# A change to a kernel

A Trainium2 kernel in raw Bass. Each change is traced through the code before it is run; then its result is given, and at the end why.

## The inputs

From the reference program:

~~~python
kernel_name = 'mk_vit_tower_d1_tok_img4096_r4_6351e1'
~~~

The reference program's inputs, by name, type and shape:

~~~text
x: float32 [32, 128, 64, 2]
L0_tok_log_dt: float32 [128]
L0_tok_B: float32 [128, 64, 2]
L0_tok_inv_A_real: float32 [128, 64]
L0_tok_A_imag: float32 [128, 64]
L0_attn_weight: float32 [1024, 1024]
L0_attn_bias: float32 [1024]
L0_ffn_W: float32 [1024, 1024]
L0_ffn_b: float32 [1024]
L0_ffn_A: float32 [4, 8, 1024]
L0_ffn_Bm: float32 [4, 1024, 8]
L0_ffn_Wr: float32 [4, 1024]
~~~

## The kernel

This version passes the check below. Parts that the changes do not touch are left out, as marked.

~~~python
from contextlib import ExitStack
from math import factorial, log, pi
import concourse.bass as bass
from concourse import mybir
F32 = mybir.dt.float32
F32R = mybir.dt.float32r
F16 = mybir.dt.float16
BF16 = mybir.dt.bfloat16
U32 = mybir.dt.uint32
ALU = mybir.AluOpType
ACT = mybir.ActivationFunctionType
AX = mybir.AxisListType
P = 128
C, H, N = 32, 128, 64
L = 1024
# ... lines 16 to 18 left out
KB = L // P
HT = 8
TT = HT * C
TILES = H // HT
SUB = TT // P
HS = P // C
KL = 3 * ER + 2
HALF = L // 2
# ... lines 27 to 33 left out
TURN_HI = 0.15915493667125702
TURN_LO = 1 / (2 * pi) - TURN_HI
LN2 = log(2)
LN2_HI = 0.693359375
LN2_LO = LN2 - LN2_HI
EXPS = 14
# ... lines 40 to 51 stand in the diff
        return
    engine.wait_ge(semaphore, value)
def program(nc, x, log_dt, B, inv_A_real, A_imag, attn_w, attn_b, ffn_w, ffn_b, lora_a, lora_b,
            gate_w, out):
    with ExitStack() as ctx:
        def sb(name, shape, dt=F32):
            return ctx.enter_context(nc.sbuf_tensor(name, shape, dt))
        def sem(name):
            return ctx.enter_context(nc.semaphore(name))
        wa_hi = sb("wa_hi", [P, KB, L], F16)
        wa_lo = sb("wa_lo", [P, KB, L], F16)
        wf_hi = sb("wf_hi", [P, KB, L], F16)
        wf_lo = sb("wf_lo", [P, KB, L], F16)
        wg = sb("wg", [P, KB, 2, G], F16)
        lb = sb("lb", [KL, L], F32R)
        ident = sb("ident", [P, P])
# ... lines 68 to 77 left out
        bias_bc = sb("bias_bc", [P, L])
        bias_stat = sb("bias_stat", [P, 4])
        top = sb("top", [P, 2, 2])
        power = sb("power", [P, 2])
        scale = sb("scale", [P, 2])
# ... lines 83 to 90 left out
        y = sb("y", [P, L])
        x1_tok = sb("x1_tok", [P, L])
        x1 = sb("x1", [P, L])
        h_tok = sb("h_tok", [P, SUB, L])
        h2_tok = sb("h2_tok", [P, SUB, L])
        xn = sb("xn", [P, L])
        x2 = sb("x2", [P, SUB, L])
        result = sb("result", [P, SUB, L])
        junk = sb("junk", [P, L], BF16)
        stat_1 = sb("stat_1", [P, 8])
        stat_2 = sb("stat_2", [P, 8])
# ... lines 102 to 106 left out
        params = sb("params", [P, 1280])
        spare = sb("spare", [P, L])
        stage = sb("stage", [P, KB, L])
        wg_hi, wg_lo = wg[:, :, 0, :], wg[:, :, 1, :]
        proj = params[:, 1100:1100 + G]
        turn, u = turn_u[:, 0, :, :], turn_u[:, 1, :, :]
        x2_tok = stage[:, 0, :]
        def by_token(buffer, part):
            return buffer.bitcast(F16).rearrange("p (s l) -> p s l", s=2)[:, part, :]
        def x1_part(part, first=False):
            return (x2[:, 1, :] if first else x1[:, :]).bitcast(F16).rearrange("p (s k t) -> p s k t", s=2, k=KB)[:, part, :, :]
        def x2_part(i, part):
            return x2[:, i, :].bitcast(F16).rearrange("p (s k t) -> p s k t", s=2, k=KB)[:, part, :, :]
        ps_g1 = ctx.enter_context(nc.psum_tensor("ps_g1", [P, 2, HALF], F32))
        ps_g2 = ctx.enter_context(nc.psum_tensor("ps_g2", [P, 2, HALF], F32))
        ps_a = ctx.enter_context(nc.psum_tensor("ps_a", [P, 2, HALF], F32))
        ps_x = ctx.enter_context(nc.psum_tensor("ps_x", [P, HALF], F32))
        ps_p = ctx.enter_context(nc.psum_tensor("ps_p", [P, HALF], F32))
        def whole(ps):
            return ps[:, :, :].rearrange("p a b -> p (a b)")
# ... lines 127 to 129 left out
        s_bias_act = sem("attn_bias_summed")
        s_bias_dve = sem("attn_bias_mean_ready")
        s_fill = sem("fills_ready")
        s_pre_act = sem("prologue_act_done")
        s_pre_dve = sem("prologue_dve_done")
        s_pre_pe = sem("prologue_pe_done")
        s_q = sem("q_copied")
        s_wload = [sem(f"weight_block_loaded_{n}") for n in range(2 * KB)]
        s_wg = sem("lora_a_loaded")
        s_wgn = sem("lora_a_loaded_for_norm")
# ... lines 140 to 148 stand in the diff
        s_wg_t = sem("lora_a_transposed")
        s_wg_hi = sem("lora_a_hi_done")
        s_wg_lo = sem("lora_a_lo_done")
        s_lb = sem("lora_b_loaded")
        s_lbn = sem("lora_b_split")
        s_lbt = sem("lora_b_transposed")
# ... lines 155 to 170 left out
        s_ssq1, s_ssq2 = sem("square_sum1_ready"), sem("square_sum2_ready")
        s_log1, s_log2 = sem("log_var1_ready"), sem("log_var2_ready")
        s_y1, s_y2 = sem("rstd_guess1_ready"), sem("rstd_guess2_ready")
# ... lines 174 to 177 left out
        s_x1, s_x2 = sem("x1_transposed"), sem("x2_transposed")
        s_g1 = sem("attn_product_done")
# ... lines 180 to 190 left out
        x_rows = x.rearrange("c h n r -> h c (n r)")
        out_rows = out.rearrange("c h l -> h c l")
        attn_rows = attn_w.rearrange("(j p) i -> j p i", p=P)
        ffn_rows = ffn_w.rearrange("(j p) i -> j p i", p=P)
        attn_slots = [h2_tok[:, 0, :], h2_tok[:, 1, :], xn[:, :], x2[:, 0, :], x2[:, 1, :], result[:, 0, :],
                      result[:, 1, :], spare[:, :]]
# ... lines 197 to 213 stand in the diff
            return SPLITS.index(n) + 1
        def low_done(n):
            return LOWS.index(n) + 1
        area = {"y": y[:, :], "x1_tok": x1_tok[:, :], "params": params[:, :], "x1": x1[:, :],
                "m": m[:, :, :, :].rearrange("p a b c -> p (a b c)"),
                "h_tok": h_tok[:, :, :].rearrange("p a b -> p (a b)"),
# ... lines 220 to 231 left out
        exps = scratch("params", 2 + 5 * N)
# ... lines 233 to 237 left out
        exp_k = scratch("params", 1 + N)
        zr, zt, zi, zk = (scratch("params", 2, N), scratch("params", 2, N), scratch("params", N),
                          scratch("params", N))
        th, ex = scratch("params", N), scratch("params", N)
        den, k1, k2 = scratch("params", N), scratch("params", N), scratch("params", N)
# ... lines 243 to 245 left out
        ph, ph_k = scratch("x1_tok", NA, N), scratch("x1", NA, N)
# ... lines 247 to 252 left out
        lbm = params[:, 0:KB * ER].rearrange("p (a b) -> p a b", b=ER)
        lbn = params[:, KB * ER:KB * (ER + KL)].bitcast(F32R).rearrange("p (a b) -> p a b", b=KL)
        lbb = params[:, KB * (ER + KL):KB * (ER + KL + 1)]
# ... lines 256 to 263 left out
        def _(sp):
# ... lines 265 to 267 left out
            def load_x(T):
                at_least(sp, s_xt, T)
                for i in range(SUB):
                    for twice in range(2):
                        sp.dma_start(x_raw[:, i, twice, :], x_rows[columns(T, i), :, :]).then_inc(s_x, 16)
            def turn_weights(first, end):
                for n in range(first, end):
                    for part in range(2):
                        if part == 0:
                            sp.wait_ge(s_whi, high_done(n))
# ... lines 278 to 284 stand in the diff
                    sp.wait_ge(s_wt, 5)
                else:
                    at_least(sp, s_g1, 2 * t + i)
                sp.wait_ge(s_hi1, 2 * t + i + 1)
                sp.dma_start_transpose(x1_part(0, first), by_token(x1_tok[:, :], 0)).then_inc(s_x1, 16)
                sp.wait_ge(s_lo1, 2 * t + i + 1)
                sp.dma_start_transpose(x1_part(1, first), by_token(x1_tok[:, :], 1)).then_inc(s_x1, 16)
            def turn_x2(t, i):
                if (t, i) == (0, 1):
                    sp.wait_ge(s_g1, 2)
                at_least(sp, s_g2, 2 * t + i - 1)
                sp.wait_ge(s_hi2, 2 * t + i + 1)
                sp.dma_start_transpose(x2_part(i, 0), by_token(x2_tok, 0)).then_inc(s_x2, 16)
                sp.wait_ge(s_lo2, 2 * t + i + 1)
                sp.dma_start_transpose(x2_part(i, 1), by_token(x2_tok, 1)).then_inc(s_x2, 16)
            def store(t, i):
                sp.wait_ge(s_result, 2 * t + i + 1)
                for q in range(HS):
                    sp.dma_start(out_rows[HT * t + HS * i + q, :, :], result[q * C:(q + 1) * C, i, :])\
# ... lines 304 to 310 left out
            sp.dma_start(bias_bc[:, :], attn_b.unsqueeze(0).broadcast_to((P, L))).then_inc(s_bias, 16)
# ... lines 312 to 315 left out
            sp.wait_ge(s_pre_pe, 2)
            for j in range(KB):
                sp.dma_start(lbm[:, j, :].rearrange("p (e r) -> p e r", e=E),
                             lora_b[:, j * P:(j + 1) * P, :].rearrange("e p r -> p e r")).then_inc(s_lb, 16)
            sp.dma_start(lbb, ffn_b.rearrange("(j p) -> p j", p=P),
                         allow_slow_non_contiguous=True).then_inc(s_lb, 16)
# ... lines 322 to 334 stand in the diff
            for t in range(1, TILES):
                for i in range(SUB):
                    store(t - 1, i)
                    if i == 0 and t + 2 < TILES:
                        load_x(t + 2)
                    if (t, i) != (TILES - 1, 1):
                        turn_x1(*after(t, i))
# ... lines 342 to 344 left out
            for o in range(2):
                sp.wait_ge(s_result_last, o + 1)
                for q in range(HS if o == 0 else 2):
                    sp.dma_start(out_rows[HT * t + HS + q, :, o * HALF:(o + 1) * HALF],
                                 result[q * C:(q + 1) * C, 1, o * HALF:(o + 1) * HALF]).then_inc(s_out[1], 16)
# ... lines 350 to 352 left out
        def _(pe):
            def turn_x(T):
                pe.wait_ge(s_x, 64 * T + 64)
                at_least(pe, s_xt_sb, T)
                for part in range(2):
                    for i in range(SUB):
                        rows = x_raw[:, i, :, :].rearrange("p d (n r) -> p r (d n)", r=2)[:, part, :]
                        mm = pe.transpose(ps_x[:, part * TT + i * P:part * TT + (i + 1) * P], rows,
                                          ident[:, :])
                mm.then_inc(s_xt, 1)
            def s4(T, i):
# ... lines 364 to 371 left out
                at_least(pe, s_xn1, 2 * T + i)
# ... lines 373 to 380 left out
            def attn_part(t, i, ks, halves=(0, 1), ps=ps_g1):
                for k in ks:
                    for part, ws in ((0, wa_hi), (0, wa_lo), (1, wa_hi)):
                        for o in halves:
                            mm = pe.matmul(ps[:, o, :], x1_part(part, ps is ps_g2)[:, k, :], ws[:, k, o * HALF:(o + 1) * HALF],
                                           start=k == 0 and part == 0 and ws is wa_hi,
                                           stop=k == KB - 1 and part == 1)
                return mm
            def attn(t, i):
                pe.wait_ge(s_x1, 32 * (2 * t + i + 1))
                at_least(pe, s_h2, 2 * t + i)
                attn_part(t, i, range(KB)).then_inc(s_g1, 1)
            def add_squares(rows, ps, first, last):
                upper = rows.bitcast(BF16).rearrange("p (l s) -> p s l", s=2)[:, 1, :]
                for k in range(KB):
                    part = upper[:, k * P:(k + 1) * P]
                    mm = pe.matmul(ps, part, part, start=first and k == 0, stop=last and k == KB - 1)
                return mm
            def square_attn(first, end):
                for n in range(first, end):
                    pe.wait_ge(s_wload[n], 16)
                    mm = add_squares(raw_block(n), ps_g2[:, 0, 0:P], n == 0, n == KB - 1)
                if end == KB:
                    mm.then_inc(s_norm, 1)
            def square_ffn(first, end):
                for n in range(first, end):
                    pe.wait_ge(s_wload[n], 16)
                    add_squares(raw_block(n), ps_p[:, 0:P], n == KB, False)
            def square_lora_a():
# ... lines 410 to 416 stand in the diff
                mm.then_inc(s_wt, 1)
            def project(t, i):
                pe.wait_ge(s_x2, 32 * (2 * t + i + 1))
                at_least(pe, s_lora_sb, 2 * t + i)
                x2_hi, x2_lo = x2_part(i, 0), x2_part(i, 1)
                for k in range(KB):
                    pe.matmul(ps_p[:, 0:2 * G], x2_hi[:, k, :], wg[:, k, :, :].rearrange("p a b -> p (a b)"),
                              start=k == 0, stop=False)
                    mm = pe.matmul(ps_p[:, 0:G], x2_lo[:, k, :], wg_hi[:, k, :], start=False, stop=k == KB - 1)
                mm.then_inc(s_proj, 1)
            def ffn_part(t, i, ks, halves=(0, 1)):
                if 0 in ks:
                    at_least(pe, s_result, 2 * t + i)
                x2_hi, x2_lo = x2_part(i, 0), x2_part(i, 1)
                for k in ks:
                    for xs, ws in ((x2_hi, wf_hi), (x2_hi, wf_lo), (x2_lo, wf_hi)):
                        for o in halves:
                            pe.matmul(ps_g2[:, o, :], xs[:, k, :], ws[:, k, o * HALF:(o + 1) * HALF],
                                      start=k == 0 and xs is x2_hi and ws is wf_hi, stop=False)
            def turn_lora(t, i):
                pe.wait_ge(s_soft, 6 * (2 * t + i) + 6)
                pe.transpose(ps_p[0:KL, P:2 * P], lora_split[:, :].bitcast(F32), ident[:, :])\
                    .then_inc(s_lora_t, 1)
            def ffn_end(t, i):
                pe.wait_ge(s_lora_sb, 2 * t + i + 1)
                for o in range(2):
                    mm = pe.matmul(ps_g2[:, o, :], lora_t[:, :], lb[:, o * HALF:(o + 1) * HALF],
                                   start=False, stop=True)
                mm.then_inc(s_g2, 1)
            def turn_lora_a():
                pe.wait_ge(s_wg, 32)
                for k in range(KB):
                    mm = pe.transpose(ps_p[:, k * G:(k + 1) * G], wg_rows[:, k * P:(k + 1) * P], ident[0:G, 0:G])
                mm.then_inc(s_wg_t, 1)
            def turn_lora_b():
                pe.wait_ge(s_lbn, 3)
                pe.wait_ge(s_h2, 1)
                for o in range(2):
                    for j in range(4):
                        mm = pe.transpose(ps_g1[0:KL, o, j * P:(j + 1) * P], lbn[:, 4 * o + j, :].bitcast(F32),
                                          ident[:, :])
# ... lines 458 to 461 left out
            pe.transpose(ps_p[:, 0:P], zr.rearrange("p a b -> p (a b)"), ident[:, :]).then_inc(s_pre_pe, 1)
            pe.wait_ge(s_pre_dve, EXPS + 8)
            pe.transpose(ps_a[:, 0, 0:P], zt.rearrange("p a b -> p (a b)"), ident[:, :]).then_inc(s_pre_pe, 1)
# ... lines 465 to 467 left out
            for first, dst, ready in ((0, ps_g1, PRE - 1), (N, ps_a, PRE)):
                pe.wait_ge(s_pre_dve, ready)
                for a in range(KB):
                    mm = pe.transpose(dst[:, a // 4, (a % 4) * P:(a % 4 + 1) * P], qn[:, a, first:first + 2 * N],
                                      ident[:, :])
                mm.then_inc(s_pre_pe, 1)
            pe.wait_ge(s_q, 1)
            turn_weight(0)
# ... lines 476 to 478 left out
            pe.wait_ge(s_top, 1)
            turn_weight(1)
            pe.wait_ge(s_q, 2)
            s4(0, 0)
            square_ffn(KB + 2, 2 * KB)
            square_lora_a()
            pe.wait_ge(s_wlo, low_done(0))
# ... lines 486 to 509 stand in the diff
            pe.wait_ge(s_wg_lo, 1)
# ... lines 511 to 522 stand in the diff
            ffn_end(0, 0)
            def step(t, i):
                b = before(t, i)
                s4(*after(t, i))
                attn(t, i)
                project(*b)
                ffn_part(*b, range(0, 6))
# ... lines 530 to 546 left out
            for o in range(2):
                cols = slice(o * HALF, (o + 1) * HALF)
                for k in range(KB):
                    if (o, k) == (0, 6):
                        turn_lora(t, 1)
                    for part, ws in ((0, wf_hi), (0, wf_lo), (1, wf_hi)):
                        pe.matmul(ps_g1[:, o, :], x2_part(1, part)[:, k, :], ws[:, k, cols],
                                  start=k == 0 and part == 0 and ws is wf_hi, stop=False)
                pe.wait_ge(s_lora_sb, 2 * TILES)
                pe.matmul(ps_g1[:, o, :], lora_t[:, :], lb[:, cols], start=False, stop=True).then_inc(s_g2_last, 1)
        @block.scalar
        def _(act):
            def copy_x(T):
                act.wait_ge(s_xt, T + 1)
                at_least(act, s_terms, 4 * T)
                act.activation(x_t[:, :, :].rearrange("p a b -> p (a b)"), ps_x[:, :], ACT.Copy)\
                    .then_inc(s_xt_sb, 1)
            def phases(T):
                at_least(act, s_frac, T)
                for k in range(HT):
                    a = act.activation(phase[:, k, :], steps_b[:, :], ACT.Identity,
                                       scale=z_turn[:, bass.ds(T * HT + k, 1)], bias=quarter[:, :])
                a.then_inc(s_quarter, 1)
            def first_decays(half):
                for k in range(HS * half, HS * half + HS):
                    a = act.activation(decay[:, k, :], steps_b[:, :], ACT.Exp, scale=z_re[:, k:k + 1])
                a.then_inc((s_decay_0, s_decay)[half], 1)
            def decays(T):
                act.wait_ge(s_u, T)
                for k in range(HT):
                    a = act.activation(decay[:, k, :], steps_b[:, :], ACT.Exp,
                                       scale=z_re[:, bass.ds(T * HT + k, 1)])
                a.then_inc(s_decay, 1)
            def sines(T):
                act.wait_ge(s_frac, T + 1)
                act.activation(turn[:, :, :], turn[:, :, :], ACT.Sin, scale=-BELOW_TWO_PI).then_inc(s_sin, 1)
                act.preload_act_table_set("natural_log_exp_and_others")
            def square_1(T, i):
                act.wait_ge(s_nm1, 2 * T + i + 1)
                act.activation(junk[:, :], whole(ps_a), ACT.Square, bias=stat_1[:, 1:2],
                               accum_out=stat_1[:, 2:3]).then_inc(s_ssq1, 1)
            def square_2(t, i):
                act.wait_ge(s_nm2, 2 * t + i + 1)
                act.activation(junk[:, :], h2_tok[:, i, :], ACT.Square, bias=stat_2[:, 1:2],
                               accum_out=stat_2[:, 2:3]).then_inc(s_ssq2, 1)
            def rstd_guess(T, i, stat, ready, log, done):
                act.wait_ge(ready, 2 * T + i + 1)
                act.activation(stat[:, 3:4], stat[:, 2:3], ACT.Ln, bias=eps[:, :], scale=1 / L).then_inc(log, 1)
                act.wait_ge(log, 2 * T + i + 1)
                act.activation(stat[:, 4:5], stat[:, 3:4], ACT.Exp, scale=-0.5).then_inc(done, 1)
            def high_1(T, i):
                act.wait_ge(s_xn1, 2 * T + i + 1)
                at_least(act, s_x1, 32 * (2 * T + i))
                act.activation(by_token(x1_tok[:, :], 0), y[:, :], ACT.Copy).then_inc(s_hi1, 1)
            def high_2(t, i):
                act.wait_ge(s_xn2, 2 * t + i + 1)
                at_least(act, s_x2, 32 * (2 * t + i))
                act.activation(by_token(x2_tok, 0), xn[:, :], ACT.Copy).then_inc(s_hi2, 1)
            def gate_exp(t, i):
# ... lines 606 to 626 stand in the diff
            act.wait_ge(s_small, 64)
            act.wait_ge(s_pre_dve, EXPS + 1)
            act.activation(th, zr[:, 0, :], ACT.Tanh, scale=0.5).then_inc(s_pre_act, 1)
            act.activation(ex, zr[:, 0, :], ACT.Exp).then_inc(s_pre_act, 1)
            act.wait_ge(s_pre_pe, 1)
            act.activation(z_re[:, :], ps_p[:, 0:P], ACT.Copy).then_inc(s_pre_act, 1)
# ... lines 633 to 639 left out
            act.activation(sn, ph, ACT.Sin, scale=-BELOW_TWO_PI)
            act.wait_ge(s_pre_dve, EXPS + 13)
            act.activation(cs, ph_k, ACT.Sin, bias=half_pi[:, :], scale=-BELOW_TWO_PI).then_inc(s_pre_act, 1)
            act.wait_ge(s_pre_pe, 2)
            act.activation(z_turn[:, :], ps_a[:, 0, 0:P], ACT.Copy).then_inc(s_pre_act, 1)
            act.wait_ge(s_pre_act, 6)
            phases(0)
            copy_x(0)
# ... lines 648 to 684 stand in the diff
                           scale=scale[:, 1:2]).then_inc(s_wg_hi, 1)
            for o in range(2):
                act.wait_ge(s_lbt, o + 1)
                act.activation(lb[:, o * HALF:(o + 1) * HALF], ps_g1[0:KL, o, :], ACT.Copy).then_inc(s_lb_sb, 1)
            decays(1)
            sines(1)
            square_2(0, 1)
            rstd_guess(0, 1, stat_2, s_ssq2, s_log2, s_y2)
            gate_exp(0, 0)
            square_1(1, 0)
            rstd_guess(1, 0, stat_1, s_ssq1, s_log1, s_y1)
            high_1(1, 0)
            high_2(0, 1)
            def step(t, i, waves):
                n = after(t, i)
                square_1(*n)
                rstd_guess(*n, stat_1, s_ssq1, s_log1, s_y1)
# ... lines 702 to 704 left out
                square_2(t, i)
                rstd_guess(t, i, stat_2, s_ssq2, s_log2, s_y2)
                gate_exp(*before(t, i))
                high_2(t, i)
# ... lines 709 to 716 left out
            square_2(t, 1)
            rstd_guess(t, 1, stat_2, s_ssq2, s_log2, s_y2)
            gate_exp(t, 0)
            high_2(t, 1)
            gate_exp(t, 1)
            act.wait_ge(s_result_last, 2)
            for q in range(2, HS):
                act.dma_start(out_rows[HT * t + HS + q, :, HALF:L], result[q * C:(q + 1) * C, 1, HALF:L])\
                    .then_inc(s_out[1], 16)
        @block.gpsimd
        def _(pool):
            pool.memset(ident[:, :], 0.0).then_inc(s_wall, 1)
            pool.wait_ge(s_wall, 1)
            pool.affine_select(out=ident[:, :], in_=ident[:, :], compare_op=ALU.not_equal, fill=1.0, base=0,
# ... lines 731 to 735 left out
            def top_over_partitions(k):
                pool.wait_ge(s_top, k + 1)
# ... lines 738 to 742 left out
        def _(dve):
            done = [0]
            def link(op, *args, **kwargs):
                at_least(dve, s_pre_dve, done[0])
# ... lines 747 to 759 left out
            link(dve.tensor_scalar, exp_k, exp_k, MAGIC, None, ALU.subtract)
# ... lines 761 to 775 left out
            link(dve.tensor_scalar, zk, zk, MAGIC, None, ALU.subtract)
# ... lines 777 to 787 left out
            link(dve.tensor_scalar, ph_k, ph, MAGIC, MAGIC, ALU.add, ALU.subtract)
            tt(ph, ph_k, ph, ALU.subtract)
# ... lines 790 to 798 left out
            tt(k_re, k2, k1, ALU.subtract)
# ... lines 800 to 802 left out
            link(dve.scalar_tensor_tensor, out=k_im, in0=k1, scalar=-1.0, in1=k2, op0=ALU.mult, op1=ALU.subtract)
# ... lines 804 to 815 left out
            tt(g[:, 0, :], ga[:, 0, :], gb[:, 1, :], ALU.subtract)
            tt(g[:, 1, :], gb[:, 0, :], ga[:, 1, :], ALU.add)
            for dst, part in ((wa, 0), (wb, 1)):
                tt(dst.rearrange("p s a n -> p (s a) n"), w2.rearrange("p s a n -> p (s a) n"),
                   g[:, part:part + 1, :].broadcast_to((P, 2 * KB, N)), ALU.mult)
            tt(qn[:, :, 0:N], wa[:, 0, :, :], wb[:, 1, :, :], ALU.subtract)
            link(dve.scalar_tensor_tensor, out=qn[:, :, N:2 * N], in0=wa[:, 1, :, :], scalar=-1.0,
                                          in1=wb[:, 0, :, :], op0=ALU.mult, op1=ALU.subtract)
            tt(qn[:, :, 2 * N:3 * N], wb[:, 1, :, :], wa[:, 0, :, :], ALU.subtract)
            assert done[0] == PRE
            def round_turns(T):
                dve.wait_ge(s_quarter, T + 1)
                dve.tensor_scalar(turn[:, :, :], phase[:, :, :], MAGIC, MAGIC, ALU.add, ALU.subtract)\
                    .then_inc(s_round, 1)
                dve.wait_ge(s_round, T + 1)
                dve.tensor_tensor(turn[:, :, :], turn[:, :, :], phase[:, :, :], ALU.subtract).then_inc(s_frac, 1)
            def make_u(T):
                dve.wait_ge(s_sin, T + 1)
                dve.wait_ge(s_decay, T + 1)
                at_least(dve, s_s4, 2 * T)
                dve.tensor_tensor(u[:, :, :], decay[:, :, :], turn[:, :, :], ALU.mult).then_inc(s_u, 1)
            def make_first_u(half):
                heads = slice(HS * half, HS * half + HS)
                dve.wait_ge(s_sin, 1)
                dve.wait_ge((s_decay_0, s_decay)[half], 1)
                dve.tensor_tensor(u[:, heads, :], decay[:, heads, :], turn[:, heads, :], ALU.mult)\
                    .then_inc((s_u_0, s_u)[half], 1)
            def make_m(T, i):
                J = 2 * T + i
                dve.wait_ge(s_xt_sb, T + 1)
                at_least(dve, s_s4, J - 1)
                if isinstance(T, int):
                    at_least(dve, s_m, J - APART)
                    at_least(dve, s_s4, min(J, APART))
                for part, dst in enumerate((m[:, i, :, :], m_im[:, :, :])):
                    c = x_t[:, part, i * P:(i + 1) * P].rearrange("p (h c) -> p h c", h=HS)\
                        .unsqueeze(2).broadcast_to((P, HS, KB, C))
                    f = (q1, q2)[part][:, :, columns(T, i)].rearrange("p a h -> p h a")\
                        .unsqueeze(3).broadcast_to((P, HS, KB, C))
                    if isinstance(T, int) and J == 0:
                        dve.wait_ge(s_q, part + 1)
                    dve.tensor_tensor(dst.rearrange("p h (a c) -> p h a c", a=KB), c, f, ALU.mult)\
                        .then_inc(s_terms, 1)
                if isinstance(T, int) and 2 * T + i < APART:
                    return
                dve.wait_ge(s_terms, 2 * J + 2)
                dve.tensor_tensor(m[:, i, :, :], m[:, i, :, :], m_im[:, :, :], ALU.add).then_inc(s_m, 1)
            def keep_h(T, i):
                J = 2 * T + i
                dve.wait_ge(s_s4, J + 1)
                dve.scalar_tensor_tensor(out=h_tok[:, i, :], in0=whole(ps_a), scalar=1.0, in1=bias_bc[:, :],
                                         op0=ALU.mult, op1=ALU.add, accum_out=stat_1[:, 0:1]).then_inc(s_htok, 1)
                dve.wait_ge(s_htok, J + 1)
                dve.tensor_scalar(stat_1[:, 1:2], stat_1[:, 0:1], -1 / L, bias_stat[:, 3:4], ALU.mult, ALU.add)\
                    .then_inc(s_nm1, 1)
            def newton(J, stat, guess, step_done):
                dve.wait_ge(guess, J + 1)
                dve.tensor_scalar(stat[:, 5:6], stat[:, 2:3], 1 / L, EPS, ALU.mult, ALU.add).then_inc(step_done, 1)
# ... lines 874 to 882 left out
            def normalise_1(T, i):
                J = 2 * T + i
                newton(J, stat_1, s_y1, s_nw1)
                at_least(dve, s_lo1, J)
                dve.tensor_scalar(y[:, :], whole(ps_a), stat_1[:, 1:2], stat_1[:, 7:8],
                                  ALU.add, ALU.mult).then_inc(s_xn1, 1)
            def low_1(T, i):
                dve.wait_ge(s_hi1, 2 * T + i + 1)
                at_least(dve, s_x1, 32 * (2 * T + i))
                dve.tensor_tensor(by_token(x1_tok[:, :], 1), y[:, :], by_token(x1_tok[:, :], 0), ALU.subtract)\
                    .then_inc(s_lo1, 1)
            def keep_h2(t, i, ps=ps_g1):
                j = 2 * t + i
                dve.wait_ge(s_g1, j + 1)
                at_least(dve, s_result, j - 1)
                dve.scalar_tensor_tensor(out=h2_tok[:, i, :], in0=whole(ps), scalar=unscale[:, 0:1],
                                         in1=h_tok[:, i, :], op0=ALU.mult, op1=ALU.add,
                                         accum_out=stat_2[:, 0:1]).then_inc(s_h2, 1)
                dve.wait_ge(s_h2, j + 1)
                dve.tensor_scalar(stat_2[:, 1:2], stat_2[:, 0:1], -1 / L, None, ALU.mult).then_inc(s_nm2, 1)
            def normalise_2(t, i):
                j = 2 * t + i
                newton(j, stat_2, s_y2, s_nw2)
                at_least(dve, s_lo2, j)
                dve.tensor_scalar(xn[:, :], h2_tok[:, i, :], stat_2[:, 1:2], stat_2[:, 7:8], ALU.add, ALU.mult)\
                    .then_inc(s_xn2, 1)
            def low_2(t, i):
                dve.wait_ge(s_hi2, 2 * t + i + 1)
                at_least(dve, s_x2, 32 * (2 * t + i))
                dve.tensor_tensor(by_token(x2_tok, 1), xn[:, :], by_token(x2_tok, 0), ALU.subtract)\
                    .then_inc(s_lo2, 1)
            def gate_begin(t, i):
                k = 6 * (2 * t + i)
                dve.wait_ge(s_proj, 2 * t + i + 1)
                dve.tensor_copy(proj[:, :], ps_p[:, 0:G]).then_inc(s_proj_sum, 1)
                dve.wait_ge(s_proj_sum, 2 * (2 * t + i) + 1)
                dve.tensor_tensor(proj[:, :], proj[:, :], ps_p[:, G:2 * G], ALU.add).then_inc(s_proj_sum, 1)
# ... lines 920 to 924 left out
            def gate_end(t, i):
# ... lines 926 to 935 left out
                at_least(dve, s_lora_t, 2 * t + i)
# ... lines 937 to 939 left out
                dve.tensor_tensor(lora_split[:, 2 * ER:3 * ER], lora[:, :],
                                  lora_split[:, 0:ER].bitcast(F32), ALU.subtract).then_inc(s_soft, 1)
            def copy_lora(t, i):
                dve.wait_ge(s_lora_t, 2 * t + i + 1)
                at_least(dve, s_g2, 2 * t + i)
                dve.tensor_copy(lora_t[:, :], ps_p[0:KL, P:2 * P]).then_inc(s_lora_sb, 1)
            def finish(t, i):
                dve.wait_ge(s_g2, 2 * t + i + 1)
                at_least(dve, s_out[i], 64 * t)
                dve.scalar_tensor_tensor(out=result[:, i, :], in0=whole(ps_g2), scalar=unscale[:, 1:2],
# ... lines 950 to 956 stand in the diff
                dve.wait_ge(s_wall, k + 2)
                dve.tensor_scalar(pw, top[:, k, 1:2], 1e-30, None, ALU.max).then_inc(s_power, 1)
                dve.wait_ge(s_power, 5 * k + 1)
                dve.tensor_scalar(pw.bitcast(U32), pw.bitcast(U32), 1, EXPONENT, ALU.logical_shift_right,
                                  ALU.bitwise_and)\
                    .then_inc(s_power, 1)
                dve.wait_ge(s_power, 5 * k + 2)
                dve.reciprocal(sc, pw).then_inc(s_power, 1)
                dve.wait_ge(s_power, 5 * k + 3)
# ... lines 966 to 978 stand in the diff
                    dve.wait_ge(s_whi, high_done(n))
                    dve.scalar_tensor_tensor(out=ffn_split(n, 1), in0=raw_block(n), scalar=scale[:, 1:2],
                                             in1=ffn_split(n, 0), op0=ALU.mult, op1=ALU.subtract).then_inc(s_wlo, 1)
            def finish_last(o):
                cols = slice(o * HALF, (o + 1) * HALF)
                dve.wait_ge(s_g2_last, o + 1)
                at_least(dve, s_out[1], 64 * (TILES - 1))
                dve.scalar_tensor_tensor(out=result[:, 1, cols], in0=ps_g1[:, o, :], scalar=unscale[:, 1:2],
                                         in1=h2_tok[:, 1, cols], op0=ALU.mult, op1=ALU.add)\
                    .then_inc(s_result_last, 1)
            def split_lora_b():
                dve.wait_ge(s_lb, 16 * (KB + 1))
                dve.tensor_scalar(lbm, lbm, LORA_SCALE, None, ALU.mult)
                dve.tensor_scalar(lbb, lbb, bias_stat[:, 1:2], None, ALU.subtract).then_inc(s_lbn, 1)
                dve.wait_ge(s_lbn, 1)
                dve.tensor_copy(lbn[:, :, 0:ER], lbm)
                dve.tensor_copy(lbn[:, :, 2 * ER:3 * ER], lbm)
                dve.tensor_copy(lbn[:, :, KL - 2:KL - 1], lbb.unsqueeze(2)).then_inc(s_lbn, 1)
                dve.wait_ge(s_lbn, 2)
# ... lines 998 to 1034 stand in the diff
            ffn_lo(13)
            keep_h2(0, 0)
            ffn_lo(14)
            round_turns(1)
            normalise_2(0, 0)
            ffn_lo(15)
            low_2(0, 0)
            dve.wait_ge(s_wg_hi, 1)
            dve.scalar_tensor_tensor(out=wg_lo, in0=ps_p[:, 0:KB * G].rearrange("p (k o) -> p k o", o=G),
                                     scalar=scale[:, 1:2], in1=wg_hi, op0=ALU.mult, op1=ALU.subtract)\
                .then_inc(s_wg_lo, 1)
            make_m(1, 0)
            dve.wait_ge(s_wf_0, 32)
            keep_h2(0, 1, ps_g2)
            make_u(1)
            gate_begin(0, 0)
            gate_end(0, 0)
            keep_h(1, 0)
            normalise_2(0, 1)
# ... lines 1054 to 1056 left out
            make_m(1, 1)
            low_2(0, 1)
            def step(t, i, following, waves):
# ... lines 1060 to 1062 left out
                if following:
                    make_m(t + 1, i)
# ... lines 1065 to 1070 left out
                keep_h2(t, i)
                gate_begin(*b)
                normalise_2(t, i)
                gate_end(*b)
                low_2(t, i)
# ... lines 1076 to 1082 left out
            keep_h2(t, 1)
            gate_begin(t, 0)
            normalise_2(t, 1)
            gate_end(t, 0)
            low_2(t, 1)
# ... lines 1088 to 1096 left out
def kernel(**inputs):
# ... lines 1098 to 1106 left out
    args.append(nc.dram_tensor("out", (C, H, L), F32, kind="ExternalOutput").ap())
    program(nc, *args)
    result = run_bass_kernel_spmd(nc, [arrays], core_ids=[0])
    return result.results[0]["out"]
~~~

## The check

Each version is built for the chip and then run in the instruction-level simulator with its race detector on. The run must end, and the outputs must be finite and agree with the reference within bounds. A version can fail by a data race, a semaphore race, a deadlock, NaN or inf, wrong values, a read of memory that it has not written, or a refusal by the build. The simulator fills memory that was never written with NaN and refuses most reads of bytes that still belong to an earlier tile.

## Change 1, to the kernel above

~~~diff
--- before.py
+++ after.py
@@ -40,12 +40,13 @@
 NOT_SIGN = 0x7FFFFFFF
 EXPONENT = 0x7F800000
 ROOT = 2.0 ** 64
-SPLITS = (0, 1, 2, 3, 4, 5, 8, 6, 9, 7, 10, 11, 12, 13, 14, 15)
-LOWS = (0, 1, 2, 3, 4, 5, 8, 6, 7, 9, 10, 11, 12, 13, 14, 15)
+SPLITS = (0, 1, 2, 3, 4, 5, 6, 7, 8, 9, 11, 10, 12, 13, 14, 15)
+LOWS = (0, 1, 2, 3, 4, 5, 6, 7, 8, 9, 11, 10, 12, 13, 14, 15)
 BELOW_PI = 3.1415925
 BELOW_TWO_PI = 6.283185
 NA = KB + 2
 APART = 3
+TURNED = KB + 3
 PRE = EXPS + 40
 def at_least(engine, semaphore, value):
     if isinstance(value, int) and value <= 0:
@@ -140,9 +141,9 @@
         s_norm = sem("weight_squares_summed")
         s_top = sem("weight_top_over_blocks")
         s_wall = sem("weight_top_over_partitions")
-        s_wt = sem("attn_weight_block_transposed")
+        s_wt = sem("weight_block_transposed")
         s_wf_0 = sem("first_ffn_rows_transposed")
-        s_wf = [sem("ffn_weight_half_0_transposed"), sem("ffn_weight_half_1_transposed")]
+        s_wf = sem("other_ffn_rows_transposed")
         s_power = sem("weight_power_done")
         s_whi = sem("weight_hi_done")
         s_wlo = sem("weight_lo_done")
@@ -197,17 +198,17 @@
         wg_rows, wg_norm_rows = spare[0:G, :], x1[0:G, :]
         def raw_block(n):
             return attn_slots[n] if n < KB else stage[:, n - KB, :]
-        def attn_columns(n, part, ks):
-            return (wa_hi, wa_lo)[part][:, ks, n * P:(n + 1) * P]
-        def attn_pieces(n):
-            ps = (ps_g1, ps_g2, ps_g1, ps_g2, ps_g2, None, ps_g2, None)[n]
+        def split_columns(n, part, ks):
+            wide = (wa_hi, wa_lo)[part] if n < KB else (wf_hi, wf_lo)[part]
+            return wide[:, ks, n % KB * P:(n % KB + 1) * P]
+        def pieces(n):
+            ps = (ps_g1, ps_g2, ps_g1, ps_g2, None, ps_g2, None, ps_g2, None, None, None)[n]
             if ps is None:
                 return [(ps_x[:, :], slice(0, 4)), (ps_p[:, :], slice(4, KB))]
             return [(whole(ps), slice(0, KB))]
         def ffn_split(n, part):
-            if n < KB + 3:
-                return by_token((h2_tok[:, 1, :], result[:, 0, :], result[:, 1, :])[n - KB], part)
-            return by_token(stage[:, n - KB - 2, :], part)
+            return by_token((h2_tok[:, 1, :], result[:, 0, :], result[:, 1, :], stage[:, 1, :],
+                             stage[:, 2, :])[n - TURNED], part)
         def ffn_columns(n, part):
             return (wf_hi, wf_lo)[part][:, :, (n - KB) * P:(n - KB + 1) * P]
         def high_done(n):
@@ -278,7 +279,7 @@
                         else:
                             sp.wait_ge(s_wlo, low_done(n))
                         sp.dma_start_transpose(ffn_columns(n, part), ffn_split(n, part))\
-                            .then_inc(s_wf_0 if n == KB else s_wf[n // 4 - 2], 16)
+                            .then_inc(s_wf_0 if n == TURNED else s_wf, 16)
             def turn_x1(t, i):
                 first = (t, i) == (0, 1)
                 if first:
@@ -322,13 +323,12 @@
             sp.wait_ge(s_norm, 2)
             turn_x1(0, 0)
             load_x(1)
-            turn_weights(KB, KB + 1)
+            turn_x1(0, 1)
             sp.wait_ge(s_wt, KB)
             load_lora_a(wg_rows, s_wg)
-            turn_x1(0, 1)
-            turn_weights(KB + 1, KB + 5)
+            turn_weights(TURNED, TURNED + 3)
             turn_x2(0, 0)
-            turn_weights(KB + 5, 2 * KB)
+            turn_weights(TURNED + 3, 2 * KB)
             load_x(2)
             turn_x1(1, 0)
             turn_x2(0, 1)
@@ -410,7 +410,7 @@
                 pe.wait_ge(s_wgn, 32)
                 add_squares(wg_norm_rows, ps_p[:, 0:P], False, True).then_inc(s_norm, 1)
             def turn_weight(n):
-                for ps, ks in attn_pieces(n):
+                for ps, ks in pieces(n):
                     for k in range(ks.start, ks.stop):
                         mm = pe.transpose(ps[:, (k - ks.start) * P:(k - ks.start + 1) * P],
                                           raw_block(n)[:, k * P:(k + 1) * P], ident[:, :])
@@ -486,24 +486,34 @@
             turn_weight(2)
             pe.wait_ge(s_wlo, low_done(1))
             turn_weight(3)
+            pe.wait_ge(s_top, 2)
+            turn_weight(4)
             pe.wait_ge(s_wlo, low_done(3))
-            turn_weight(4)
-            pe.wait_ge(s_top, 2)
             turn_weight(5)
+            pe.wait_ge(s_x1, 32)
+            attn_part(0, 0, range(0, 2), (0,))
             pe.wait_ge(s_wlo, low_done(4))
             turn_weight(6)
-            pe.wait_ge(s_x1, 32)
-            attn_part(0, 0, range(0, 4), (0,))
             s4(0, 1)
+            attn_part(0, 0, range(2, 4), (0,))
             pe.wait_ge(s_wlo, low_done(5))
             turn_weight(7)
             attn_part(0, 0, range(4, KB), (0,))
+            pe.wait_ge(s_wlo, low_done(6))
+            turn_weight(8)
             pe.wait_ge(s_wlo, low_done(7))
-            attn_part(0, 0, range(KB), (1,)).then_inc(s_g1, 1)
+            attn_part(0, 0, range(0, 4), (1,))
+            pe.wait_ge(s_wlo, low_done(8))
+            turn_weight(9)
+            attn_part(0, 0, range(4, KB), (1,)).then_inc(s_g1, 1)
+            pe.wait_ge(s_x1, 64)
+            attn_part(0, 1, range(0, 1), ps=ps_g2)
+            pe.wait_ge(s_wlo, low_done(9))
+            turn_weight(10)
+            attn_part(0, 1, range(1, 6), ps=ps_g2)
+            pe.wait_ge(s_wlo, low_done(10))
             turn_x(1)
             turn_lora_a()
-            pe.wait_ge(s_x1, 64)
-            attn_part(0, 1, range(0, 6), ps=ps_g2)
             turn_lora_b()
             attn_part(0, 1, range(6, KB), ps=ps_g2).then_inc(s_g1, 1)
             pe.wait_ge(s_wg_hi, 1)
@@ -511,12 +521,11 @@
             project(0, 0)
             pe.wait_ge(s_lb_sb, 2)
             pe.wait_ge(s_wf_0, 32)
-            pe.wait_ge(s_wf[0], 96)
             pe.wait_ge(s_h2, 2)
             ffn_part(0, 0, range(0, 3), (0,))
             s4(1, 0)
             ffn_part(0, 0, range(3, KB), (0,))
-            pe.wait_ge(s_wf[1], 128)
+            pe.wait_ge(s_wf, 128)
             ffn_part(0, 0, range(0, 3), (1,))
             turn_lora(0, 0)
             ffn_part(0, 0, range(3, KB), (1,))
@@ -606,21 +615,18 @@
                 act.wait_ge(s_soft, 6 * (2 * t + i) + 2)
                 act.activation(gates[:, :], proj[:, ER:G], ACT.Exp, scale=unscale[:, 1:2], bias=stat_g[:, 1:2],
                                accum_out=stat_g[:, 2:3]).then_inc(s_gexp, 1)
-            def attn_hi(*blocks):
+            def turned_hi(*blocks):
                 for n in blocks:
-                    act.wait_ge(s_power, 5)
+                    act.wait_ge(s_power, 5 * (1 + n // KB))
                     act.wait_ge(s_wt, n + 1)
-                    for ps, ks in attn_pieces(n):
-                        a = act.activation(attn_columns(n, 0, ks), ps.rearrange("p (k o) -> p k o", o=P), ACT.Copy,
-                                           scale=scale[:, 0:1])
+                    for ps, ks in pieces(n):
+                        a = act.activation(split_columns(n, 0, ks), ps.rearrange("p (k o) -> p k o", o=P), ACT.Copy,
+                                           scale=scale[:, n // KB:n // KB + 1])
                     a.then_inc(s_whi, 1)
             def ffn_hi(*blocks):
                 for n in blocks:
                     act.wait_ge(s_power, 10)
-                    if n < KB + 3:
-                        act.wait_ge(s_wt, (2, 6, 7)[n - KB])
-                    else:
-                        act.wait_ge(s_wlo, low_done(n - 2))
+                    act.wait_ge(s_wt, (2, 6, 7, KB + 2, KB + 3)[n - TURNED])
                     act.activation(ffn_split(n, 0), raw_block(n), ACT.Copy, scale=scale[:, 1:2]).then_inc(s_whi, 1)
             act.preload_act_table_set("exp_and_others")
             act.wait_ge(s_fill, 1)
@@ -648,37 +654,35 @@
             act.wait_ge(s_bias, 16)
             act.activation(bias_bc[:, :], bias_bc[:, :], ACT.Copy, accum_out=bias_stat[:, 0:1])\
                 .then_inc(s_bias_act, 1)
+            act.wait_ge(s_bias_dve, 1)
+            act.activation(bias_bc[:, :], bias_bc[:, :], ACT.Identity, bias=bias_stat[:, 1:2],
+                           accum_out=bias_stat[:, 2:3]).then_inc(s_bias_act, 1)
             act.wait_ge(s_pre_pe, 3)
             act.activation(q1[:, :, :].rearrange("p a b -> p (a b)"), whole(ps_g1), ACT.Copy).then_inc(s_q, 1)
             act.wait_ge(s_pre_pe, 4)
             act.activation(q2[:, :, :].rearrange("p a b -> p (a b)"), whole(ps_a), ACT.Copy).then_inc(s_q, 1)
             sines(0)
             first_decays(1)
-            act.wait_ge(s_bias_dve, 1)
-            act.activation(bias_bc[:, :], bias_bc[:, :], ACT.Identity, bias=bias_stat[:, 1:2],
-                           accum_out=bias_stat[:, 2:3]).then_inc(s_bias_act, 1)
-            attn_hi(0, 1)
+            turned_hi(0, 1)
             square_1(0, 0)
             rstd_guess(0, 0, stat_1, s_ssq1, s_log1, s_y1)
+            turned_hi(2)
             high_1(0, 0)
-            attn_hi(2, 3)
-            attn_hi(4, 5)
-            ffn_hi(8)
-            attn_hi(6)
-            ffn_hi(9)
-            attn_hi(7)
+            turned_hi(3, 4, 5, 6, 7)
             square_1(0, 1)
             rstd_guess(0, 1, stat_1, s_ssq1, s_log1, s_y1)
-            ffn_hi(10)
+            turned_hi(8)
             high_1(0, 1)
-            ffn_hi(11, 12, 13)
+            turned_hi(9)
+            ffn_hi(11)
+            turned_hi(10)
+            ffn_hi(12, 13)
             phases(1)
             copy_x(1)
             ffn_hi(14)
             square_2(0, 0)
             rstd_guess(0, 0, stat_2, s_ssq2, s_log2, s_y2)
             ffn_hi(15)
-            act.wait_ge(s_wlo, low_done(8))
             high_2(0, 0)
             act.wait_ge(s_wg_t, 1)
             act.activation(wg_hi, ps_p[:, 0:KB * G].rearrange("p (k o) -> p k o", o=G), ACT.Copy,
@@ -950,7 +954,7 @@
                                          in1=h2_tok[:, i, :], op0=ALU.mult, op1=ALU.add).then_inc(s_result, 1)
             def weight_norms(k, ps):
                 dve.wait_ge(s_norm, k + 1)
-                dve.scalar_tensor_tensor(out=y[:, k * P:(k + 1) * P], in0=ps, scalar=1.0, in1=ident[:, :],
+                dve.scalar_tensor_tensor(out=x1[:, (6 + k) * P:(7 + k) * P], in0=ps, scalar=1.0, in1=ident[:, :],
                                          op0=ALU.mult, op1=ALU.mult, accum_out=top[:, k, 0:1]).then_inc(s_top, 1)
             def split_scales(k):
                 pw, sc, un = power[:, k:k + 1], scale[:, k:k + 1], unscale[:, k:k + 1]
@@ -966,13 +970,14 @@
                 dve.tensor_scalar(sc, sc, WSCALE / ROOT, None, ALU.mult).then_inc(s_power, 1)
                 dve.tensor_scalar(un, pw, ROOT / (WSCALE * XSCALE), None, ALU.mult).then_inc(s_power, 1)
                 dve.wait_ge(s_power, 5 * k + 5)
-            def attn_lo(*blocks):
+            def turned_lo(*blocks):
                 for n in blocks:
                     dve.wait_ge(s_whi, high_done(n))
-                    for ps, ks in attn_pieces(n):
-                        a = dve.scalar_tensor_tensor(out=attn_columns(n, 1, ks),
-                                                     in0=ps.rearrange("p (k o) -> p k o", o=P), scalar=scale[:, 0:1],
-                                                     in1=attn_columns(n, 0, ks), op0=ALU.mult, op1=ALU.subtract)
+                    for ps, ks in pieces(n):
+                        a = dve.scalar_tensor_tensor(out=split_columns(n, 1, ks),
+                                                     in0=ps.rearrange("p (k o) -> p k o", o=P),
+                                                     scalar=scale[:, n // KB:n // KB + 1],
+                                                     in1=split_columns(n, 0, ks), op0=ALU.mult, op1=ALU.subtract)
                     a.then_inc(s_wlo, 1)
             def ffn_lo(*blocks):
                 for n in blocks:
@@ -998,37 +1003,39 @@
                 dve.tensor_tensor(lbn[:, :, ER:2 * ER], lbm, lbn[:, :, 0:ER].bitcast(F32), ALU.subtract)
                 dve.tensor_tensor(lbn[:, :, KL - 1:KL], lbb.unsqueeze(2), lbn[:, :, KL - 2:KL - 1].bitcast(F32),
                                   ALU.subtract).then_inc(s_lbn, 1)
+            dve.wait_ge(s_bias_act, 1)
+            dve.tensor_scalar(bias_stat[:, 1:2], bias_stat[:, 0:1], -1 / L, None, ALU.mult).then_inc(s_bias_dve, 1)
             round_turns(0)
             dve.wait_ge(s_pre_dve, PRE)
             weight_norms(0, ps_g2[:, 0, 0:P])
             make_m(0, 0)
             make_first_u(0)
-            dve.wait_ge(s_bias_act, 1)
-            dve.tensor_scalar(bias_stat[:, 1:2], bias_stat[:, 0:1], -1 / L, None, ALU.mult).then_inc(s_bias_dve, 1)
             split_scales(0)
             dve.wait_ge(s_bias_act, 2)
             dve.tensor_scalar(bias_stat[:, 3:4], bias_stat[:, 2:3], 1 / L, None, ALU.mult).then_inc(s_bias_dve, 1)
             dve.wait_ge(s_bias_dve, 2)
             keep_h(0, 0)
-            attn_lo(0, 1)
+            turned_lo(0, 1)
             normalise_1(0, 0)
+            weight_norms(1, ps_p[:, 0:P])
+            turned_lo(2)
             low_1(0, 0)
-            attn_lo(2, 3)
+            turned_lo(3)
+            make_first_u(1)
             dve.wait_ge(s_lo1, 1)
-            weight_norms(1, ps_p[:, 0:P])
-            make_first_u(1)
+            make_m(0, 1)
+            turned_lo(4)
             split_scales(1)
-            attn_lo(4)
-            make_m(0, 1)
-            attn_lo(5)
-            ffn_lo(8)
-            attn_lo(6)
+            turned_lo(5, 6)
             keep_h(0, 1)
-            attn_lo(7)
+            turned_lo(7)
             normalise_1(0, 1)
-            ffn_lo(9)
+            turned_lo(8)
             low_1(0, 1)
-            ffn_lo(10, 11, 12)
+            turned_lo(9)
+            ffn_lo(11)
+            turned_lo(10)
+            ffn_lo(12)
             split_lora_b()
             dve.tensor_scalar(lora_split[:, KL - 2:KL], ones[:, 0:2], scale[:, 1:2], XSCALE, ALU.mult, ALU.mult)\
                 .then_inc(s_lbn, 1)
~~~

### Trace

1. Hunks in diff order.
 - Constants: `SPLITS`, `LOWS` reordered; `TURNED = KB + 3` = 11 added.
 - Semaphores: `s_wf` becomes one semaphore; `s_wt` only changes its name string.
 - `split_columns`, `pieces`, `ffn_split`: ffn blocks 8, 9, 10 now go through PE and PSUM (`ps_x` + `ps_p`); block 4 moves to `ps_x`/`ps_p`, block 5 stays on `ps_g2`; ffn slots are indexed by `n - TURNED`.
 - SP: `s_wf_0` belongs to block 11, all later blocks to `s_wf`; `turn_x1(0, 1)` moves earlier, `turn_weights` ranges change.
 - PE: new order of `turn_weight(2..10)` among the attn parts; one wait `s_wf >= 128`.
 - ACT: `turned_hi`, new `ffn_hi` waits, bias pass moved up, `wait_ge(s_wlo, low_done(8))` removed.
 - DVE: `weight_norms` writes `x1[:, (6 + k) * P:(7 + k) * P]` instead of `y`; `turned_lo`; prologue tail reordered.

2. Split counters. `SPLITS` = 0..9, 11, 10, 12..15. ACT issues `turned_hi(0, 1)`, 2, 3..7, 8, 9, `ffn_hi(11)`, 10, then 12, 13, 14, 15. DVE issues 0, 1, 2, 3, 4, 5, 6, 7, 8, 9, 11, 10, 12, then 13, 14, 15. Both match, so `high_done(10)` = 12 and `low_done(10)` = 12. Counts agree.

3. PSUM reuse. Does a transpose overwrite a block not yet split?
 - Block 2 (`ps_g1`) waits `low_done(0)` = 1, and block 3 (`ps_g2`) waits `low_done(1)` = 2.
 - Block 4 uses `ps_x` and `ps_p`. `s_top >= 2` covers the norm read of `ps_p`, and DVE reaches `weight_norms(1)` only after `make_m(0, 0)`, which waits `s_xt_sb >= 1`, so `copy_x(0)` has left `ps_x`.
 - Block 5 waits for 3; 6 for 4; 7 for 5; 8 for 6; 9 for 8; 10 for 9.
 - `turn_x(1)` and `turn_lora_a()` follow `low_done(10)`.
 - `attn_part(0, 0, range(0, 2), (0,))` overwrites block 2's bank after `s_wlo >= 4`, which includes block 2. `attn_part(0, 1, ..., ps=ps_g2)` follows `low_done(7)`.
 These close.

4. Weight columns. Half 0 of attn reads columns of blocks 0 to 3 after `s_wlo >= 4`; half 1 reads blocks 4 to 7 after `low_done(7)` = 8. Half 0 of ffn reads blocks 8, 9, 10 after `s_wlo >= 12` and block 11 after `s_wf_0 >= 32` (two DMAs of 16). Half 1 reads blocks 12 to 15: 4 × 2 × 16 = 128, which is exactly `pe.wait_ge(s_wf, 128)`. Closed.

5. Slots in `ffn_split`. Block 11 lands in attn slot 1 (wait `s_wt >= 2`), 12 in slot 5 (6), 13 in slot 6 (7), 14 in `stage[:, 1, :]`, raw block 9 (10), 15 in `stage[:, 2, :]`, raw block 10 (11). Each wait is the transpose of the block living there. `keep_h2(0, 1, ps_g2)` rewrites slot 1 after `dve.wait_ge(s_wf_0, 32)`. `result[:, 0, :]` is rewritten after `s_g2`, whose matmuls follow `s_wf >= 128`. The removed ACT wait guarded `x2_tok` = `stage[:, 0, :]`, raw block 8; only PE reads that raw block now, and `turned_hi(8)` waited `s_wt >= 9`. Closed.

6. Cycles. The moved bias pass needs `s_bias_dve >= 1`, which DVE gives after `s_bias_act >= 1`, incremented by the preceding ACT instruction. `keep_h(0, 1)` needs `s4(0, 1)`, which PE issues after `low_done(4)` and `turn_weight(6)`; DVE has done `turned_lo(4)` and needs blocks 5 and 6, both transposed by then. Block 7 follows on `low_done(5)`. `turn_x1(0, 1)` needs `s_wt >= 5` and `high_1(0, 1)`, which ACT reaches after `turned_hi(8)`; PE transposes block 8 before it waits `s_x1 >= 64`. No cycle.

7. The new junk output: `out=x1[:, (6 + k) * P:(7 + k) * P]`. For k = 0 that is fp32 columns 768 to 895, for k = 1 columns 896 to 1023, on all 128 partitions. Does k = 1 meet the transposes into `x1`? `x1_part(0)` covers fp32 columns 0 to 511; `x1_part(1)` covers 512 to 1023 and waits `s_lo1 >= 1`, from `low_1(0, 0)`, issued on DVE after `weight_norms(1)`. The Trainium skill states that the VectorE queue is strict FIFO and that a held-back next op starts after the pipe empties. No fault is seen there. The printed scratch in `x1`, `ph_k`, takes 10 × 64 = 640 columns, if it starts the area.

8. Does k = 0 meet any other owner of `x1`? `wg_norm_rows` is `x1[0:G, :]`: rows 0 to G-1, all 1024 columns. PE reads them in `square_lora_a`: `add_squares(wg_norm_rows, ps_p[:, 0:P], False, True)` runs k = 0 to 7, so k = 6 reads columns 768 to 895 of rows 0 to G-1. These are the bytes `weight_norms(0)` writes in the same rows.

9. Who orders the three accesses?
 - DVE write: `dve.wait_ge(s_norm, 1)`, raised by `square_attn`.
 - PE read: issued after `pe.wait_ge(s_top, 1)`, so it comes after that write.
 - DMA fill: `load_lora_a` into `wg_norm_rows`, signalled on `s_wgn`, and the only printed waiter is `pe.wait_ge(s_wgn, 32)` inside `square_lora_a`, later than `s_top >= 1`.
 So no printed DVE wait orders the write after the fill. The reverse order needs the fill to be issued after `s_top >= 1`. The call is in left-out SP lines; `load_lora_a` is used in the SP body, and the printed SP text from `sp.wait_ge(s_pre_pe, 2)` to `sp.wait_ge(s_norm, 2)` holds no such call, so it stands before the lora_b loads, at the prologue's pace. Its exact wait is not visible. Before the change the junk was in `y`, and nothing printed in the old code required the fill to follow `s_top`.

10. Consequences either way. With the fill unordered against `weight_norms(0)`, two engines write the same rows and columns with no semaphore between them. Were the fill certainly earlier, the squares of lora_a in columns 768 to 895 would be taken from diagonal sums of attn squares, spoiling `top[:, 1, :]` only as a scale bound. Only a fill held back until `s_top` would be clean. The skill warns that DMA completion is known from its full semaphore count alone, and DVE does not wait on `s_wgn`.

11. Remaining places. `make_m(0, 1)` waits `s_s4 >= 1`, available early. The `y` reuse that motivated the move is real: `weight_norms(1)` now sits between `normalise_1(0, 0)` and `low_1(0, 0)`, and no longer touches `y`. The operands of `turned_hi` and `turned_lo` keep the old shapes, one PSUM tensor input and fp16 SBUF tensors. Nothing else is found.

12. Weighing. The weight re-routing closes on its counts. The open place is `weight_norms(0)` writing `x1[:, 768:896]` over `wg_norm_rows`, whose DMA fill has no printed ordering against DVE. The deciding issue point is left out, but its place on SP points to the prologue. The forecast is a data race between that DMA and the DVE write, with spoiled norms as the lesser alternative.

Verdict before the run: it fails with a data race (chance of passing: 24 in 100).

### Result

The version failed with a data race.

~~~text
RaceCondition: Single-core race (core 0)
WRITE(x1) without proper synchronization with prior op WRITE(x1) that updates lora_a_loaded_for_norm to 16, but this WRITE only waited on lora_a_loaded_for_norm >= 0. The prior op is SDMA packets on HWDGE queue of SP (qSPDynamicHW) engines 0,1,2,3,4,5,6,7,8,9,10,11,12,13,14,15 (#25 on engine 0).
Prior Instruction I-78 :  SP DMACopy wait:S[prologue_dve_done]>=54 out=[dt.float32@x1_set:[[1024, 32], [1, 1024]]] in=[dt.float32@in_L0_ffn_A_set:[[1024, 32], [1, 1024]]] queue=qSPDynamicHW mode=Copy oob_is_err=True cce_op=AluOpType.bypass single_packet=False ant_dge_precooked=True  update:S[lora_a_loaded_for_norm]+=16
Current Instruction I-2608 : DVE TensorScalarPtr wait:S[weight_squares_summed]>=1 out=[dt.float32@x1_set+768:[[1024, 128], [1, 128]], dt.float32@top_set:[[4, 128], [1, 1]]] in=[dt.float32@ps_g2_set:[[1024, 128], [1, 128]], 1, dt.float32@ident_set:[[128, 128], [1, 128]]] op0=AluOpType.mult reverse0=False op1=AluOpType.mult reverse1=False apply_transpose=False is_tensor_scalar_addr=False is_scalar_tensor_tensor=True is_tensor_tensor_scan=False negate_second_output=False  update:S[weight_top_over_blocks]++1
~~~

## Trying a fix

Steps 8 to 10 found this. The prior write is the SP fill of `wg_norm_rows` in `x1`, issued at `prologue_dve_done` >= 54; the current one is `weight_norms(0)` at `x1` + 768, waiting only for `weight_squares_summed` >= 1. It needs bytes outside the live lora_a rows.

~~~diff
--- before.py
+++ after.py
@@ -955,5 +955,5 @@
             def weight_norms(k, ps):
                 dve.wait_ge(s_norm, k + 1)
-                dve.scalar_tensor_tensor(out=x1[:, (6 + k) * P:(7 + k) * P], in0=ps, scalar=1.0, in1=ident[:, :],
+                dve.scalar_tensor_tensor(out=(y, x1)[k][:, 7 * k * P:(7 * k + 1) * P], in0=ps, scalar=1.0, in1=ident[:, :],
                                          op0=ALU.mult, op1=ALU.mult, accum_out=top[:, k, 0:1]).then_inc(s_top, 1)
             def split_scales(k):
~~~

`weight_norms(0)` returns to `y[:, 0:128]`, its old place, before `normalise_1(0, 0)` fills `y`. `weight_norms(1)` keeps `x1[:, 896:1024]`: `s_norm` >= 2 comes after the PE read of `wg_norm_rows`, which waited for `s_wgn` >= 32, and the second `x1` transpose waits for the later `low_1(0, 0)`. No count or space changes. The main risk is another race in the reordered prologue, hidden until now or resting on left-out lines. Chance of passing: 77 in 100.

The patched version passed the check.

The run confirms that the patch removes the reported race and shows no other; the patched version was not run on a chip. It cures the fault by separating the bytes, with no wait added. Only the k = 0 half of the move to `x1` is given up; the rest of the change stays. "waiting only for" holds for the instruction: DVE had also passed `dve.wait_ge(s_pre_dve, PRE)`, which says nothing of the fill's completion.

## Why change 1 failed

Rule (Trainium skill, DMA page): a DMA's data is known to have landed only at its full semaphore count. DVE's earlier wait, `s_pre_dve >= PRE`, is 14 + 40 = 54, the same value that releases the fill, so it orders nothing after the fill. Before the change both products went to `y`, which the fill does not touch.

On a chip the order is equally open. A product landing after the fill would enter the squares `square_lora_a` sums, and so the bound behind the shared scale. Whether outputs would leave tolerance is not run.

The trace in hindsight. The forecast was right. Step 9 decided it, and step 8 supplied the overlap.

Steps 9 and 12 rested on left-out SP lines for the fill's issue point; the message settles that doubt, showing a wait for `prologue_dve_done` at 54 and none on `s_top`. The effect of spoiled norms in step 10 remains not run. Step 7's clearance of k = 1 also holds against the fill, since `s_norm >= 2` follows the PE read behind `s_wgn >= 32`; the patched version keeps that half of the move and passed.

Step 1 has a false clause: block 5 does not stay on `ps_g2`. In the old `attn_pieces` it used `ps_x`/`ps_p`, as block 7 did, and blocks 4 and 6 used `ps_g2`; the new `pieces` swaps them, so 4 and 6 use `ps_x`/`ps_p` and 5 and 7 use `ps_g2`. Step 3 counts with the new places, so the forecast does not depend on the slip.

To carry over. When a discarded output is moved into an existing buffer, list every alias of that buffer, including DMA destinations on a few rows, and check the writing engine, not just the later reader. Where the bytes overlap, the write must either be complete before the DMA is issued, or come after the DMA's full semaphore count and after the last read of the loaded data. Either order may be reached through another engine's waits.
